# A change to a kernel

A Trainium2 kernel in raw Bass. Each change is traced through the code before it is run; then its result is given, and at the end why.

## The inputs

From the reference program:

~~~python
kernel_name = 'mk_adaln_ffn_d1_seqx_r8_7691d2'
~~~

The reference program's inputs, by name, type and shape:

~~~text
x: float32 [16, 128, 256]
cond_2048: float32 [16, 256]
L0_cond_Wq: float32 [128, 128]
L0_cond_Wo: float32 [128, 128]
L0_ffn_up_weight: float32 [1024, 256]
L0_ffn_down_weight: float32 [256, 1024]
L0_ffn_up_scale: float32 [1024]
L0_ffn_down_scale: float32 [256]
L0_ffn_output_scale: float32 [1]
~~~

## The kernel

This version passes the check below. Parts that the changes do not touch are left out, as marked.

~~~python
from contextlib import ExitStack
import concourse.bass as bass
from concourse import mybir
F32 = mybir.dt.float32
F32R = mybir.dt.float32r
BF16 = mybir.dt.bfloat16
ACT = mybir.ActivationFunctionType
ALU = mybir.AluOpType
AX_X = mybir.AxisListType.X
B, D, T = 16, 128, 256
NH = 8
# ... lines 12 to 17 stand in the diff
SCALE = DK ** -0.5
NEG = -1e30 / SCALE
BLOCKS = 2 * T // 32
RING = 4
ROW_MID, ROW_HI, ROW_R, ROW_LO, ROW_NEG = 0, DK, 2 * DK, 2 * DK + 1, 3 * DK + 1
ROWS = 3 * DK + 2
K_MASKED = 6 * DK + 1
K_ALL = K_MASKED + 2
class Slot:
    def __init__(self, turn, j):
        self.turn, self.j = turn, j
        self.b = turn * RING + (2 + j)
        self.odd = j % 2 == 1
        self.pair = turn * 2 + j // 2
        self.pair_buf = (j // 2) % 2
    def batch(self, d):
        n = 2 + self.j + d
# ... lines 35 to 41 stand in the diff
            return ctx.enter_context(nc.sbuf_tensor(name, shape, dt))
        def pb(name):
# ... lines 44 to 51 stand in the diff
        wo_pad = sb("wo_pad", [P, 2, D])
        up_raw = sb("up_raw", [P, TT, HID])
        down_raw = sb("down_raw", [P, HT, T])
        up_sign = sb("up_sign", [P, TT, HID], F32R)
        down_sign = sb("down_sign", [P, HT, T], F32R)
        up_sc = sb("up_sc", [P, HT])
        down_sc = sb("down_sc", [P, T])
        out_sc = sb("out_sc", [P, 1])
        out_scale = sb("out_scale", [P, T])
        ident = sb("ident", [P, P], BF16)
        mask16 = sb("mask16", [B, T])
        r16 = sb("r16", [B, T], BF16)
        neg16 = sb("neg16", [B, T], BF16)
        x_masked = [sb(f"x_masked{i}", [P, T]) for i in range(2)]
        x_copy = [sb(f"x_copy{i}", [P, T]) for i in range(2)]
        q_parts = [sb(f"q_parts{i}", [P, 3, T], BF16) for i in range(2)]
        q_rest = sb("q_rest", [P, T])
        key_stack = [sb(f"key_stack{i}", [P, NH, T], BF16) for i in range(RING)]
        query_stack = [sb(f"query_stack{i}", [P, NH, T], BF16) for i in range(RING)]
        v_ones = [sb(f"v_ones{i}", [P, TT, NH, 32]) for i in range(RING)]
        maxima = sb("maxima", [P, 2, HALF, TT])
        neg_max = sb("neg_max", [P, 2, 2, HALF * TT], BF16)
        neg_max_rows = [sb(f"neg_max_rows{i}", [2 * HALF * TT, P], BF16) for i in range(2)]
        probs = sb("probs", [P, NH, TT * T])
        turned_context = sb("turned_context", [P, 2 * T])
        inverse_sums = sb("inverse_sums", [P, BLOCKS])
        normal_context = sb("normal_context", [P, 2 * T])
        context = sb("context", [P, 2, T])
# ... lines 80 to 82 left out
        hid_hi = sb("hid_hi", [P, HT, 2 * D], F32R)
        hid_lo = sb("hid_lo", [P, HT, 2 * D], F32R)
        ps_exp = [pb(f"ps_exp{i}") for i in range(2)]
        ps_max = [pb(f"ps_max{i}") for i in range(2)]
        ps_ctx = pb("ps_ctx")
        ps_proj = pb("ps_proj")
        ps_up = pb("ps_up")
        ps_down = pb("ps_down")
        ps_neg_max = ps_proj[0:2 * HALF * TT, 0:P // 2].bitcast(BF16)
        weights_loaded, wo_loaded = sem("weights_loaded"), sem("wo_loaded")
        x_first, x_rest = sem("x_first"), sem("x_rest")
        mask_loaded, mask_stored = sem("mask_loaded"), sem("mask_stored")
        ffn_loaded, scales_loaded = sem("ffn_loaded"), sem("scales_loaded")
        parts_stored = sem("parts_stored")
        stack_loaded = [sem(f"stack_loaded{i}") for i in range(RING)]
        max_loaded = [sem(f"max_loaded{i}") for i in range(2)]
# ... lines 99 to 107 stand in the diff
        q_hi_done, v_done, max_copied = sem("q_hi_done"), sem("v_done"), sem("max_copied")
        exp_done, o_hi_done, relu_done = sem("exp_done"), sem("o_hi_done"), sem("relu_done")
        mask_rows_made = sem("mask_rows_made")
        scale_made = sem("scale_made")
        q_rest_done, q_mid_done, q_lo_done = sem("q_rest_done"), sem("q_mid_done"), sem("q_lo_done")
        maxed, max_hi_done, max_split = sem("maxed"), sem("max_hi_done"), sem("max_split")
        context_turned, inverted, normalised = sem("context_turned"), sem("inverted"), sem("normalised")
        context_done, o_lo_done = sem("context_done"), sem("o_lo_done")
        hid_hi_done, scaled = sem("hid_hi_done"), sem("scaled")
        block = ctx.enter_context(nc.Block())
# ... lines 118 to 129 stand in the diff
            def load_parts(b, r):
                def rows(at, n, twice=False):
                    src = parts[b, at:at + n, :]
                    if twice:
                        src = bass.AP(src.tensor, src.offset, [[0, 2], [NH * T, n], [1, NH * T]])
                    return src
                key, query, done = key_stack[r], query_stack[r], stack_loaded[r]
                sp.dma_start(key[0:2 * DK, :, :], rows(ROW_MID, DK, True)).then_inc(done, 16)
                sp.dma_start(query[0:4 * DK, :, :], rows(ROW_MID, 2 * DK, True)).then_inc(done, 16)
                sp.dma_start(key[2 * DK:4 * DK, :, :], rows(ROW_HI, DK, True)).then_inc(done, 16)
                sp.dma_start(key[4 * DK:5 * DK, :, :], rows(ROW_HI, DK)).then_inc(done, 16)
                sp.dma_start(query[4 * DK:5 * DK, :, :], rows(ROW_LO, DK)).then_inc(done, 16)
                sp.dma_start(key[5 * DK:K_MASKED, :, :], rows(ROW_LO, DK + 1)).then_inc(done, 16)
                sp.dma_start(query[5 * DK:K_MASKED, :, :], rows(ROW_HI, DK + 1)).then_inc(done, 16)
            def store_parts(b, i):
                dst = parts[b, 0:2 * DK, :].rearrange("(s d) (h t) -> (d h) s t", s=2, h=NH)
                sp.wait_ge(q_hi_done, b + 1)
                sp.wait_ge(q_mid_done, b + 1)
                sp.dma_start(dst, q_parts[i][:, 0:2, :]).then_inc(parts_stored, 16)
# ... lines 149 to 177 stand in the diff
                    sp.dma_start(wo_pad[32 * j:32 * j + DK, :, :],
                                 wo_t.rearrange("(g j d) o -> j d g o", g=2, j=HALF)[j]).then_inc(wo_loaded, 16)
                sp.dma_start(up_raw[:, :, :], up_t.rearrange("(k p) n -> p k n", p=P)).then_inc(ffn_loaded, 16)
                sp.dma_start(down_raw[:, :, :], down_t.rearrange("(k p) n -> p k n", p=P)).then_inc(ffn_loaded, 16)
# ... lines 182 to 203 stand in the diff
                store_out(B // 2 - 1)
                sp.wait_ge(out_stored, 16 * (B // 2))
# ... lines 206 to 225 stand in the diff
                                        ALU.subtract).then_inc(hid_lo_done, 1)
            def residual(pair):
# ... lines 228 to 241 stand in the diff
                for t in range(HT):
                    hid_low(B // 2 - 1, t)
                residual(B // 2 - 1)
# ... lines 245 to 260 stand in the diff
                if not (isinstance(b, int) and b == 0 and h < 2):
                    pe.wait_ge(maxed, b * NH + (h - 1))
                for t in range(TT):
                    mm = nc.tensor.matmul(ps_max[h % 2][:, t * T:(t + 1) * T],
                                          query_stack[r][0:K_MASKED, h, t * P:(t + 1) * P],
                                          key_stack[r][0:K_MASKED, h, :], start=True, stop=True)
                mm.then_inc(max_scored, 1)
            def score_exp(b, r, h):
                if h % HALF == 0:
                    pe.wait_ge(max_loaded[h // HALF], b * 16 + 16)
                if not (isinstance(b, int) and b == 0 and h < 2):
                    pe.wait_ge(exp_done, b * NH + (h - 1))
                for t in range(TT):
                    mm = nc.tensor.matmul(ps_exp[h % 2][:, t * T:(t + 1) * T],
                                          key_stack[r][0:K_ALL, h, t * P:(t + 1) * P],
                                          query_stack[r][0:K_ALL, h, :], start=True, stop=True)
                mm.then_inc(exp_scored, 1)
            def turn_maxima(b, half):
                pe.wait_ge(max_split, b * 2 + (half + 1))
                if half == 1:
                    pe.wait_ge(max_copied, b * 2 + 1)
                nc.tensor.transpose(ps_neg_max, neg_max[:, half, :, :].rearrange("p s c -> p (s c)"),
                                    ident[:, :]).then_inc(max_turned, 1)
            def attend(b, r, half):
                pe.wait_ge(exp_done, b * NH + (half + 1) * HALF)
                if half == 0:
                    pe.wait_ge(v_done, b + 1)
                for t in range(TT):
                    for j in range(HALF):
                        h = half * HALF + j
                        mm = nc.tensor.matmul(ps_ctx[32 * j:32 * j + 32, half * T:(half + 1) * T],
                                              v_ones[r][:, t, h, :], probs[:, h, t * T:(t + 1) * T],
                                              start=t == 0, stop=t == TT - 1)
                mm.then_inc(attended, 1)
            def project_out(b):
                pe.wait_ge(context_done, b + 1)
                for t in range(TT):
                    for g in range(2):
                        mm = nc.tensor.matmul(ps_ctx[:, t * D:(t + 1) * D], context[:, g, t * P:(t + 1) * P],
                                              wo_pad[:, g, :], start=g == 0, stop=g == 1)
                mm.then_inc(out_projected, 1)
            def up(pair, i, t):
                if t == 0:
                    pe.wait_ge(o_lo_done, pair * 2 + 2)
                else:
                    pe.wait_ge(relu_done, pair * HT + t)
                for n, (k, part) in enumerate((k, part) for k in range(TT) for part in (o_hi, o_lo)):
                    mm = nc.tensor.matmul(ps_up[:, 0:2 * D], up_sign[:, k, t * P:(t + 1) * P],
                                          part[i][:, k, :, :].rearrange("p b s -> p (b s)"),
                                          start=n == 0, stop=n == 2 * TT - 1)
                mm.then_inc(up_done, 1)
            def down(pair, bi, t):
                if bi == 0:
                    pe.wait_ge(hid_lo_done, pair * HT + (t + 1))
                for part in (hid_hi, hid_lo):
                    mm = nc.tensor.matmul(ps_down[:, bi * T:(bi + 1) * T], part[:, t, bi * D:(bi + 1) * D],
                                          down_sign[:, t, :], start=t == 0 and part is hid_hi,
                                          stop=t == HT - 1 and part is hid_lo)
                if bi == 1 and t == HT - 1:
# ... lines 320 to 367 stand in the diff
                for t in range(HT):
                    up(B // 2 - 1, 1, t)
                for bi in range(2):
                    for t in range(HT):
                        down(B // 2 - 1, bi, t)
# ... lines 373 to 385 stand in the diff
            def exps(b, h):
                act.wait_ge(exp_scored, b * NH + (h + 1))
                if h % HALF == 0 and not (isinstance(b, int) and b == 0):
                    act.wait_ge(attended, b * 2 + (h // HALF - 1))
                nc.scalar.activation(probs[:, h, :], ps_exp[h % 2][:, :], ACT.Exp, scale=SCALE).then_inc(exp_done, 1)
            def o_high(b, pair_buf, bi):
                act.wait_ge(out_projected, b + 1)
                nc.scalar.copy(o_hi[pair_buf][:, :, bi, :],
                               ps_ctx[:, 0:T].rearrange("p (t d) -> p t d", t=TT)).then_inc(o_hi_done, 1)
            def relu(pair, t):
# ... lines 396 to 474 stand in the diff
                                        ps_ctx[:, 0:T].rearrange("p (t d) -> p t d", t=TT),
                                        o_hi[pair_buf][:, :, bi, :], ALU.subtract).then_inc(o_lo_done, 1)
            def hid_high(pair, t):
                dve.wait_ge(relu_done, pair * HT + (t + 1))
                nc.vector.tensor_copy(hid_hi[:, t, :], hidden[:, t, :]).then_inc(hid_hi_done, 1)
            def scale_out(pair):
                dve.wait_ge(down_done, pair + 1)
                nc.vector.tensor_tensor(out_all[:, bass.ds(pair * 2, 2), :],
                                        ps_down[:, :].rearrange("p (b t) -> p b t", b=2),
                                        out_scale[:, :].rearrange("p (a t) -> p a t", a=1).broadcast_to([P, 2, T]),
                                        ALU.mult).then_inc(scaled, 1)
            def first():
                dve.wait_ge(mask_loaded, 16)
                nc.vector.tensor_copy(r16[:, :], mask16[:, :])
# ... lines 489 to 535 stand in the diff
                scale_out(B // 2 - 1)
            pipeline(dve, first, slot, last)
def kernel(x, cond_2048, L0_cond_Wq, L0_cond_Wo, L0_ffn_up_weight, L0_ffn_down_weight, L0_ffn_up_scale,
           L0_ffn_down_scale, L0_ffn_output_scale):
    import numpy as np
    import concourse.bacc as bacc
    from concourse import mybir as mb
    from concourse.bass_utils import run_bass_kernel_spmd
    nc = bacc.Bacc("TRN2", target_bir_lowering=False, num_devices=1)
    wq_t = np.asarray(L0_cond_Wq).T
    laid = {
        "x": np.asarray(x),
        "mask": np.asarray(cond_2048),
        "wq_by_head": wq_t,
        "wq_by_dim": wq_t.reshape(D, NH, DK).transpose(0, 2, 1).reshape(D, D),
        "wo_t": np.asarray(L0_cond_Wo).T,
# ... lines 552 to 563 left out
~~~

## The check

Each version is built for the chip and then run in the instruction-level simulator with its race detector on. The run must end, and the outputs must be finite and agree with the reference within bounds. A version can fail by a data race, a semaphore race, a deadlock, NaN or inf, wrong values, a read of memory that it has not written, or a refusal by the build. The simulator fills memory that was never written with NaN and refuses most reads of bytes that still belong to an earlier tile.

## Change 1, to the kernel above

~~~diff
--- before.py
+++ after.py
@@ -12,6 +12,7 @@
 DK = D // NH
 HID = 1024
 P = 128
+UP_FROM = 5
 TT = T // P
 HT = HID // P
 HALF = NH // 2
@@ -35,7 +36,7 @@
         return self.turn * RING + n, n % RING, self.turn + n // RING
 def attention_ffn(nc, x, mask, wq_by_head, wq_by_dim, wo_t, up_t, down_t, up_scale, down_scale,
                   output_scale, out):
-    parts = nc.dram_tensor("parts_dram", (B, ROWS, NH * T), BF16, kind="Internal").ap()
+    parts = nc.dram_tensor("parts_dram", (B + 1, ROWS, NH * T), BF16, kind="Internal").ap()
     ctx = ExitStack()
     with ctx:
         def sb(name, shape, dt=F32):
@@ -44,8 +45,8 @@
             return ctx.enter_context(nc.psum_tensor(name, [P, 512], F32))
         def sem(name):
             return ctx.enter_context(nc.semaphore(name))
-        x_all = sb("x_all", [P, B, T])
-        mask_all = sb("mask_all", [P, B, T])
+        x_all = sb("x_all", [P, B + 1, T])
+        mask_all = sb("mask_all", [P, B + 1, T])
         out_all = sb("out_all", [P, B, T])
         wq_h = sb("wq_h", [P, D])
         wq_d = sb("wq_d", [P, D])
@@ -99,9 +100,10 @@
         out_stored = sem("out_stored")
         zeroed, constants_set = sem("zeroed"), sem("constants_set")
         ident_zeroed, ident_made = sem("ident_zeroed"), sem("ident_made")
-        x_masked_ready, x_prepared = sem("x_masked_ready"), sem("x_prepared")
+        x_masked_ready, x_copied = sem("x_masked_ready"), sem("x_copied")
         hid_lo_done, out_ready = sem("hid_lo_done"), sem("out_ready")
-        projected, max_scored, exp_scored = sem("projected"), sem("max_scored"), sem("exp_scored")
+        q_projected, v_projected = sem("q_projected"), sem("v_projected")
+        max_scored, exp_scored = sem("max_scored"), sem("exp_scored")
         max_turned, attended, out_projected = sem("max_turned"), sem("attended"), sem("out_projected")
         up_done, down_done = sem("up_done"), sem("down_done")
         signs_made = sem("signs_made")
@@ -118,12 +120,12 @@
         def pipeline(engine, first, slot, last):
             first()
             for j in (-2, -1):
-                slot(Slot(0, j), attends_before=j == -1, ffn=False, ahead1=True, ahead2=True)
+                slot(Slot(0, j), before=j == -1, ffn=False, ahead1=True, ahead2=True, ahead3=True)
             with engine.Fori(0, (B - RING) // RING) as turn:
                 for j in range(RING):
-                    slot(Slot(turn, j), attends_before=True, ffn=True, ahead1=True, ahead2=True)
+                    slot(Slot(turn, j), before=True, ffn=True, ahead1=True, ahead2=True, ahead3=True)
             for j in (0, 1):
-                slot(Slot((B - RING) // RING, j), attends_before=True, ffn=True, ahead1=j == 0, ahead2=False)
+                slot(Slot((B - RING) // RING, j), before=True, ffn=True, ahead1=j == 0, ahead2=False, ahead3=False)
             last()
         @block.sync
         def _(sp):
@@ -149,29 +151,30 @@
                 dst = parts[b, ROW_LO:ROW_LO + DK, :].rearrange("d (h t) -> (d h) t", h=NH)
                 sp.wait_ge(q_lo_done, b + 1)
                 sp.dma_start(dst, q_parts[i][:, 2, :]).then_inc(parts_stored, 16)
-            def load_maxima(b, r, half):
-                sp.wait_ge(max_copied, b * 2 + (half + 1))
-                sp.dma_start(query_stack[r][K_MASKED:K_ALL, half * HALF:(half + 1) * HALF, :],
-                             neg_max_rows[half][:, :]).then_inc(max_loaded[half], 16)
             def first():
                 sp.dma_start(x_all[:, 0:2, :], x[0:2].rearrange("b p t -> p b t")).then_inc(x_first, 16)
                 sp.dma_start(mask_all[:, 0:2, :], mask[0:2, :].partition_broadcast(P)).then_inc(x_first, 16)
+                sp.dma_start(wq_d[:, :], wq_by_dim).then_inc(weights_loaded, 16)
                 sp.dma_start(mask16[:, :], mask).then_inc(mask_loaded, 16)
                 sp.dma_start(wq_h[:, :], wq_by_head).then_inc(weights_loaded, 16)
-                sp.dma_start(wq_d[:, :], wq_by_dim).then_inc(weights_loaded, 16)
                 sp.wait_ge(mask_rows_made, 1)
                 for row, rows in ((ROW_R, r16), (ROW_NEG, neg16)):
-                    for h in range(NH):
-                        sp.dma_start(parts[:, row, h * T:(h + 1) * T], rows[:, :]).then_inc(mask_stored, 16)
-                sp.wait_ge(mask_stored, 2 * NH * 16)
-                for b in range(2):
-                    store_parts(b, b)
-                    sp.wait_ge(parts_stored, 32 * (b + 1))
-                    if b == 0:
-                        sp.wait_ge(constants_set, 1)
-                    load_parts(b, b)
+                    src = rows[:, :].rearrange("b (a t) -> b a t", a=1).broadcast_to([B, NH, T])
+                    sp.dma_start(parts[0:B, row, :].rearrange("b (h t) -> b h t", h=NH), src).then_inc(mask_stored, 16)
+                store_parts(0, 0)
                 sp.dma_start(x_all[:, 2:B, :], x[2:B].rearrange("b p t -> p b t")).then_inc(x_rest, 16)
+                sp.wait_ge(mask_stored, 2 * 16)
+                sp.wait_ge(constants_set, 1)
+                sp.wait_ge(parts_stored, 32)
+                load_parts(0, 0)
+                store_parts(1, 1)
                 sp.dma_start(mask_all[:, 2:B, :], mask[2:B, :].partition_broadcast(P)).then_inc(x_rest, 16)
+                sp.dma_start(x_all[:, B, :], x[0]).then_inc(x_rest, 16)
+                sp.dma_start(mask_all[:, B, :], mask[0, :].partition_broadcast(P)).then_inc(x_rest, 16)
+                sp.wait_ge(parts_stored, 64)
+                sp.wait_ge(constants_set, 2)
+                load_parts(1, 1)
+                store_parts(2, 0)
                 load_maxima(0, 0, 0)
                 sp.wait_ge(zeroed, 1)
                 for j in range(HALF):
@@ -182,22 +185,28 @@
                 sp.dma_start(up_sc[:, :], up_scale).then_inc(scales_loaded, 16)
                 sp.dma_start(down_sc[:, :], down_scale.partition_broadcast(P)).then_inc(scales_loaded, 16)
                 sp.dma_start(out_sc[:, :], output_scale.partition_broadcast(P)).then_inc(scales_loaded, 16)
+                sp.wait_ge(constants_set, RING)
+            def load_maxima(b, r, half):
+                sp.wait_ge(max_copied, b * 2 + (half + 1))
+                sp.dma_start(query_stack[r][K_MASKED:K_ALL, half * HALF:(half + 1) * HALF, :],
+                             neg_max_rows[half][:, :]).then_inc(max_loaded[half], 16)
             def store_out(pair):
                 sp.wait_ge(out_ready, pair + 1)
                 sp.dma_start(out[bass.ds(pair * 2, 2)].rearrange("b p t -> p b t"),
                              out_all[:, bass.ds(pair * 2, 2), :]).then_inc(out_stored, 16)
-            def slot(s, attends_before, ffn, ahead1, ahead2):
+            def slot(s, before, ffn, ahead1, ahead2, ahead3):
                 b, r, _ = s.batch(0)
                 load_maxima(b, r, 1)
                 if ahead2:
                     b2, r2, _ = s.batch(2)
-                    store_parts(b2, r2 % 2)
+                    sp.wait_ge(parts_stored, b2 * 32 + 32)
+                    load_parts(b2, r2)
+                if ahead3:
+                    b3, r3, _ = s.batch(3)
+                    store_parts(b3, r3 % 2)
                 if ahead1:
                     b1, r1, _ = s.batch(1)
                     load_maxima(b1, r1, 0)
-                if ahead2:
-                    sp.wait_ge(parts_stored, b2 * 32 + 32)
-                    load_parts(b2, r2)
                 if ffn and s.odd:
                     store_out(s.pair)
             def last():
@@ -206,20 +215,25 @@
             pipeline(sp, first, slot, last)
         @block.gpsimd
         def _(pool):
-            def prepare(b, i):
+            def mask_x(b, i):
                 nc.gpsimd.tensor_tensor(x_masked[i][:, :], x_all[:, b, :], mask_all[:, b, :],
                                         ALU.mult).then_inc(x_masked_ready, 1)
-                nc.gpsimd.tensor_copy(x_copy[i][:, :], x_all[:, b, :]).then_inc(x_prepared, 1)
+            def copy_x(b, i):
+                nc.gpsimd.tensor_copy(x_copy[i][:, :], x_all[:, b, :]).then_inc(x_copied, 1)
             def first():
                 pool.wait_ge(x_first, 32)
-                for b in range(2):
-                    prepare(b, b)
+                mask_x(0, 0)
+                mask_x(1, 1)
+                copy_x(0, 0)
+                copy_x(1, 1)
                 nc.gpsimd.memset(ident[:, :], 0.0).then_inc(ident_zeroed, 1)
                 pool.wait_ge(ident_zeroed, 1)
                 nc.gpsimd.affine_select(out=ident[:, :], in_=ident[:, :], compare_op=ALU.not_equal, fill=1.0,
                                         base=0, pattern=[[-1, P]], channel_multiplier=1).then_inc(ident_made, 1)
                 nc.gpsimd.memset(wo_pad[:, :, :], 0.0).then_inc(zeroed, 1)
-                pool.wait_ge(x_rest, 32)
+                pool.wait_ge(x_rest, 64)
+                pool.wait_ge(q_projected, 1)
+                mask_x(2, 0)
             def hid_low(pair, t):
                 pool.wait_ge(hid_hi_done, pair * HT + (t + 1))
                 nc.gpsimd.tensor_tensor(hid_lo[:, t, :], hidden[:, t, :], hid_hi[:, t, :],
@@ -228,14 +242,18 @@
                 pool.wait_ge(scaled, pair + 1)
                 o = out_all[:, bass.ds(pair * 2, 2), :]
                 nc.gpsimd.tensor_tensor(o, o, x_all[:, bass.ds(pair * 2, 2), :], ALU.add).then_inc(out_ready, 1)
-            def slot(s, attends_before, ffn, ahead1, ahead2):
-                if ahead2:
+            def slot(s, before, ffn, ahead1, ahead2, ahead3):
+                if ahead3:
                     b2, r2, _ = s.batch(2)
-                    pool.wait_ge(projected, b2 - 1)
-                    prepare(b2, r2 % 2)
+                    b3, r3, _ = s.batch(3)
+                    pool.wait_ge(v_projected, b2 - 1)
+                    pool.wait_ge(q_projected, b3 - 1)
+                    mask_x(b3, r3 % 2)
+                    copy_x(b2, r2 % 2)
                 if ffn:
-                    for t in range(HALF):
-                        hid_low(s.pair, t + (HALF if s.odd else 0))
+                    first_t = NH - UP_FROM - 1
+                    for t in range(first_t, HT) if s.odd else range(first_t):
+                        hid_low(s.pair, t)
                     if s.odd:
                         residual(s.pair)
             def last():
@@ -245,16 +263,20 @@
             pipeline(pool, first, slot, last)
         @block.tensor
         def _(pe):
-            def project(b, i, after_maxima):
+            def project_q(b, i, copied):
                 pe.wait_ge(x_masked_ready, b + 1)
-                if after_maxima is not None:
-                    pe.wait_ge(max_copied, after_maxima)
-                nc.tensor.matmul(ps_proj[:, 0:T], wq_d[:, :], x_masked[i][:, :], start=True, stop=True)
-                pe.wait_ge(x_prepared, b + 1)
+                if copied is not None:
+                    pe.wait_ge(max_copied, copied)
+                nc.tensor.matmul(ps_proj[:, 0:T], wq_d[:, :], x_masked[i][:, :],
+                                 start=True, stop=True).then_inc(q_projected, 1)
+            def project_v(b, i):
+                pe.wait_ge(x_copied, b + 1)
+                if not (isinstance(b, int) and b == 0):
+                    pe.wait_ge(v_done, b)
                 for t in range(TT):
-                    mm = nc.tensor.matmul(ps_proj[:, T + t * D:T + (t + 1) * D], x_copy[i][:, t * P:(t + 1) * P],
+                    mm = nc.tensor.matmul(ps_down[:, t * D:(t + 1) * D], x_copy[i][:, t * P:(t + 1) * P],
                                           wq_h[:, :], start=True, stop=True)
-                mm.then_inc(projected, 1)
+                mm.then_inc(v_projected, 1)
             def score_max(b, r, uses, h):
                 if h == 0:
                     pe.wait_ge(stack_loaded[r], uses * 112 + 112)
@@ -320,48 +342,62 @@
                     mm.then_inc(down_done, 1)
             def first():
                 pe.wait_ge(weights_loaded, 32)
-                project(0, 0, None)
+                project_q(0, 0, None)
                 pe.wait_ge(q_rest_done, 1)
-                project(1, 1, None)
+                project_q(1, 1, None)
+                project_v(0, 0)
+                project_v(1, 1)
+                pe.wait_ge(q_rest_done, 2)
+                project_q(2, 0, None)
                 pe.wait_ge(ident_made, 1)
                 for h in range(NH):
                     score_max(0, 0, 0, h)
                     if h == 5:
-                        pe.wait_ge(q_rest_done, 2)
+                        pe.wait_ge(q_rest_done, 3)
                         turn_maxima(0, 0)
-                pe.wait_ge(wo_loaded, 16 * HALF)
-                pe.wait_ge(signs_made, 2)
-            def slot(s, attends_before, ffn, ahead1, ahead2):
+            def slot(s, before, ffn, ahead1, ahead2, ahead3):
                 b, r, uses = s.batch(0)
+                if ahead1:
+                    b1, r1, uses1 = s.batch(1)
+                if ahead2:
+                    b2, r2, _ = s.batch(2)
+                    b3, r3, _ = s.batch(3)
                 for h in range(NH):
+                    score_exp(b, r, h)
+                    if ahead1:
+                        score_max(b1, r1, uses1, h)
                     if h == 0:
                         turn_maxima(b, 1)
-                    score_exp(b, r, h)
-                    if ahead1:
-                        b1, r1, uses1 = s.batch(1)
-                        score_max(b1, r1, uses1, h)
-                    if h == 0 and attends_before:
+                    if h == 0 and before:
                         attend(b - 1, (r - 1) % RING, 1)
-                    if h == 1 and ahead2:
-                        b2, r2, _ = s.batch(2)
-                        project(b2, r2 % 2, b * 2 + 2)
-                    if h == 2 and attends_before:
+                    if h == 2 and ahead3:
+                        project_q(b3, r3 % 2, b * 2 + 2)
+                    if h == 3 and before:
+                        if isinstance(b, int) and b == 1:
+                            pe.wait_ge(wo_loaded, 16 * HALF)
                         project_out(b - 1)
+                    if h == 3 and ahead2:
+                        project_v(b2, r2 % 2)
+                    if h == 4 and ahead1:
+                        if ahead3:
+                            pe.wait_ge(q_rest_done, b3 + 1)
+                        turn_maxima(b1, 0)
                     if h == 5:
-                        if attends_before:
+                        if before:
                             pe.wait_ge(o_lo_done, b)
                         attend(b, r, 0)
-                    if h == 6 and ahead1:
-                        if ahead2:
-                            pe.wait_ge(q_rest_done, b2 + 1)
-                        turn_maxima(b1, 0)
-                    if ffn and not s.odd and h >= 4:
-                        up(s.pair, s.pair_buf, h - 4)
-                    if ffn and s.odd and h < 4:
-                        up(s.pair, s.pair_buf, h + 4)
-                    if ffn and s.odd and h >= 4:
-                        for t in range(4):
-                            down(s.pair, (h - 4) // 2, (h % 2) * 4 + t)
+                    if ffn and not s.odd and h >= UP_FROM:
+                        up(s.pair, s.pair_buf, h - UP_FROM)
+                    if ffn and s.odd and h < UP_FROM:
+                        up(s.pair, s.pair_buf, h + NH - UP_FROM)
+                    if ffn and s.odd and h >= UP_FROM:
+                        if h == UP_FROM and ahead2:
+                            pe.wait_ge(v_done, b2 + 1)
+                        n = 2 * HT // (NH - UP_FROM)
+                        for i in range((h - UP_FROM) * n, (h - UP_FROM + 1) * n if h < NH - 1 else 2 * HT):
+                            down(s.pair, i // HT, i % HT)
+                if isinstance(b, int) and b == 1:
+                    pe.wait_ge(signs_made, 2)
             def last():
                 attend(B - 1, (B - 1) % RING, 1)
                 project_out(B - 1)
@@ -373,13 +409,15 @@
             pipeline(pe, first, slot, last)
         @block.scalar
         def _(act):
-            def split_projection(b, i, r):
-                act.wait_ge(projected, b + 1)
+            def q_high(b, i):
+                act.wait_ge(q_projected, b + 1)
                 if not (isinstance(b, int) and b < 2):
                     act.wait_ge(parts_stored, (b - 1) * 32)
                 nc.scalar.copy(q_parts[i][:, 1, :], ps_proj[:, 0:T]).then_inc(q_hi_done, 1)
+            def values(b, r):
+                act.wait_ge(v_projected, b + 1)
                 nc.scalar.copy(v_ones[r][:, :, :, 0:DK],
-                               ps_proj[:, T:2 * T].rearrange("p (t h d) -> p t h d", t=TT, h=NH)).then_inc(v_done, 1)
+                               ps_down[:, 0:T].rearrange("p (t h d) -> p t h d", t=TT, h=NH)).then_inc(v_done, 1)
             def copy_maxima(b, half):
                 act.wait_ge(max_turned, b * 2 + (half + 1))
                 nc.scalar.copy(neg_max_rows[half][:, :], ps_neg_max).then_inc(max_copied, 1)
@@ -396,79 +434,95 @@
                 act.wait_ge(up_done, pair * HT + (t + 1))
                 nc.scalar.activation(hidden[:, t, :], ps_up[:, 0:2 * D], ACT.Relu,
                                      scale=up_sc[:, t:t + 1]).then_inc(relu_done, 1)
-            def slot(s, attends_before, ffn, ahead1, ahead2):
+            def slot(s, before, ffn, ahead1, ahead2, ahead3):
                 b, r, _ = s.batch(0)
                 for h in range(NH):
+                    exps(b, h)
                     if h == 0:
                         copy_maxima(b, 1)
-                    exps(b, h)
-                    if h == 2 and ahead2:
+                    if h == 2 and ahead3:
+                        b3, r3, _ = s.batch(3)
+                        q_high(b3, r3 % 2)
+                    if h == 3 and before:
+                        o_high(b - 1, ((r - 1) % RING) // 2, (r - 1) % 2)
+                    if h == 3 and ahead2:
                         b2, r2, _ = s.batch(2)
-                        split_projection(b2, r2 % 2, r2)
-                    if h == 3 and attends_before:
-                        o_high(b - 1, ((r - 1) % RING) // 2, (r - 1) % 2)
-                    if h == 6 and ahead1:
+                        values(b2, r2)
+                    if h == 4 and ahead1:
                         copy_maxima(s.batch(1)[0], 0)
-                    if ffn and not s.odd and h >= 4:
-                        relu(s.pair, h - 4)
-                    if ffn and s.odd and h < 4:
-                        relu(s.pair, h + 4)
+                    if ffn and not s.odd and h >= UP_FROM:
+                        relu(s.pair, h - UP_FROM)
+                    if ffn and s.odd and h < UP_FROM:
+                        relu(s.pair, h + NH - UP_FROM)
+                    if isinstance(b, int) and b == 0 and h == 4:
+                        act.wait_ge(ffn_loaded, 32)
+                        nc.scalar.sign(up_sign[:, :, :], up_raw[:, :, :]).then_inc(signs_made, 1)
+                    if isinstance(b, int) and b == 1 and h == 4:
+                        nc.scalar.sign(down_sign[:, :, :], down_raw[:, :, :]).then_inc(signs_made, 1)
+                        act.wait_ge(scales_loaded, 48)
             def last():
                 o_high(B - 1, 1, 1)
                 for t in range(HT):
                     relu(B // 2 - 1, t)
             def first():
-                for b in range(2):
-                    split_projection(b, b, b)
+                q_high(0, 0)
+                q_high(1, 1)
+                values(0, 0)
+                values(1, 1)
+                q_high(2, 0)
                 copy_maxima(0, 0)
-                act.wait_ge(ffn_loaded, 32)
-                nc.scalar.sign(up_sign[:, :, :], up_raw[:, :, :]).then_inc(signs_made, 1)
-                nc.scalar.sign(down_sign[:, :, :], down_raw[:, :, :]).then_inc(signs_made, 1)
-                act.wait_ge(scales_loaded, 48)
             pipeline(act, first, slot, last)
         @block.vector
         def _(dve):
-            def split_projection(b, i):
-                if not (isinstance(b, int) and b == 0):
-                    dve.wait_ge(q_lo_done, b)
-                dve.wait_ge(v_done, b + 1)
-                dve.wait_ge(q_hi_done, b + 1)
-                nc.vector.tensor_tensor(q_rest[:, :], ps_proj[:, 0:T], q_parts[i][:, 1, :],
-                                        ALU.subtract).then_inc(q_rest_done, 1)
-                dve.wait_ge(q_rest_done, b + 1)
-                nc.vector.tensor_copy(q_parts[i][:, 0, :], q_rest[:, :]).then_inc(q_mid_done, 1)
-                dve.wait_ge(q_mid_done, b + 1)
-                nc.vector.tensor_tensor(q_parts[i][:, 2, :], q_rest[:, :], q_parts[i][:, 0, :],
-                                        ALU.subtract).then_inc(q_lo_done, 1)
+            def split_projection(b, i, steps=(0, 1, 2)):
+                if 0 in steps:
+                    if not (isinstance(b, int) and b == 0):
+                        dve.wait_ge(q_lo_done, b)
+                    dve.wait_ge(q_hi_done, b + 1)
+                    nc.vector.tensor_tensor(q_rest[:, :], ps_proj[:, 0:T], q_parts[i][:, 1, :],
+                                            ALU.subtract).then_inc(q_rest_done, 1)
+                if 1 in steps:
+                    dve.wait_ge(q_rest_done, b + 1)
+                    nc.vector.tensor_copy(q_parts[i][:, 0, :], q_rest[:, :]).then_inc(q_mid_done, 1)
+                if 2 in steps:
+                    dve.wait_ge(q_mid_done, b + 1)
+                    nc.vector.tensor_tensor(q_parts[i][:, 2, :], q_rest[:, :], q_parts[i][:, 0, :],
+                                            ALU.subtract).then_inc(q_lo_done, 1)
             def maximum(b, h):
                 dve.wait_ge(max_scored, b * NH + (h + 1))
                 nc.vector.reduce_max(maxima[:, h // HALF, h % HALF, :],
                                      ps_max[h % 2][:, :].rearrange("p (t k) -> p t k", t=TT),
                                      AX_X).then_inc(maxed, 1)
-            def split_maxima(b, half):
+            def split_maxima(b, half, part):
                 m = maxima[:, half, :, :].rearrange("p h t -> p (h t)")
-                dve.wait_ge(maxed, b * NH + (half + 1) * HALF)
-                nc.vector.tensor_scalar(neg_max[:, half, 0, :], m, -1.0, None, ALU.mult).then_inc(max_hi_done, 1)
-                dve.wait_ge(max_hi_done, b * 2 + (half + 1))
-                nc.vector.scalar_tensor_tensor(out=neg_max[:, half, 1, :], in0=m, scalar=-1.0,
-                                               in1=neg_max[:, half, 0, :], op0=ALU.mult,
-                                               op1=ALU.subtract).then_inc(max_split, 1)
-            def normalise(b):
+                if part == 0:
+                    dve.wait_ge(maxed, b * NH + (half + 1) * HALF)
+                    nc.vector.tensor_scalar(neg_max[:, half, 0, :], m, -1.0, None, ALU.mult).then_inc(max_hi_done, 1)
+                else:
+                    dve.wait_ge(max_hi_done, b * 2 + (half + 1))
+                    nc.vector.scalar_tensor_tensor(out=neg_max[:, half, 1, :], in0=m, scalar=-1.0,
+                                                   in1=neg_max[:, half, 0, :], op0=ALU.mult,
+                                                   op1=ALU.subtract).then_inc(max_split, 1)
+            def normalise(b, step):
                 turned = turned_context[:, :].rearrange("p (n c) -> p n c", c=32)
-                dve.wait_ge(attended, b * 2 + 2)
-                nc.vector.transpose(turned_context[:, :], ps_ctx[:, :]).then_inc(context_turned, 1)
-                dve.wait_ge(context_turned, b + 1)
-                nc.vector.reciprocal(inverse_sums[:, :], turned[:, :, DK]).then_inc(inverted, 1)
-                dve.wait_ge(inverted, b + 1)
-                if not (isinstance(b, int) and b == 0):
-                    dve.wait_ge(context_done, b)
-                nc.vector.tensor_tensor(normal_context[:, :].rearrange("p (n c) -> p n c", c=32)[:, :, 0:DK],
-                                        turned[:, :, 0:DK],
-                                        inverse_sums[:, :].rearrange("p (n a) -> p n a", a=1).broadcast_to(
-                                            [P, BLOCKS, DK]), ALU.mult).then_inc(normalised, 1)
-                dve.wait_ge(normalised, b + 1)
-                nc.vector.transpose(context[:, :, :].rearrange("p g t -> p (g t)"),
-                                    normal_context[:, :]).then_inc(context_done, 1)
+                if step == 0:
+                    dve.wait_ge(attended, b * 2 + 2)
+                    nc.vector.transpose(turned_context[:, :], ps_ctx[:, :]).then_inc(context_turned, 1)
+                if step == 1:
+                    dve.wait_ge(context_turned, b + 1)
+                    nc.vector.reciprocal(inverse_sums[:, :], turned[:, :, DK]).then_inc(inverted, 1)
+                if step == 2:
+                    dve.wait_ge(inverted, b + 1)
+                    if not (isinstance(b, int) and b == 0):
+                        dve.wait_ge(context_done, b)
+                    nc.vector.tensor_tensor(normal_context[:, :].rearrange("p (n c) -> p n c", c=32)[:, :, 0:DK],
+                                            turned[:, :, 0:DK],
+                                            inverse_sums[:, :].rearrange("p (n a) -> p n a", a=1).broadcast_to(
+                                                [P, BLOCKS, DK]), ALU.mult).then_inc(normalised, 1)
+                if step == 3:
+                    dve.wait_ge(normalised, b + 1)
+                    nc.vector.transpose(context[:, :, :].rearrange("p g t -> p (g t)"),
+                                        normal_context[:, :]).then_inc(context_done, 1)
             def o_low(b, pair_buf, bi):
                 dve.wait_ge(o_hi_done, b + 1)
                 nc.vector.tensor_tensor(o_lo[pair_buf][:, :, bi, :],
@@ -489,47 +543,59 @@
                 nc.vector.tensor_scalar(neg16[:, :], mask16[:, :], -NEG, NEG, ALU.mult,
                                         ALU.add).then_inc(mask_rows_made, 1)
                 for r in range(RING):
-                    one = nc.vector.memset(key_stack[r][6 * DK:K_ALL, :, :], 1.0)
-                for i in range(RING):
-                    one = nc.vector.memset(v_ones[i][:, :, :, DK:2 * DK], 1.0)
+                    nc.vector.memset(key_stack[r][6 * DK:K_ALL, :, :], 1.0).then_inc(constants_set, 1)
+                    if r == 0:
+                        split_projection(0, 0)
+                        split_projection(1, 1)
+                    if r == 1:
+                        for v in v_ones:
+                            nc.vector.memset(v[:, :, :, DK:2 * DK], 1.0)
+                        split_projection(2, 0)
                 nc.vector.memset(normal_context[:, :], 0.0)
-                one.then_inc(constants_set, 1)
-                for b in range(2):
-                    split_projection(b, b)
                 for h in range(NH):
                     maximum(0, h)
-                    if h == HALF - 1:
-                        split_maxima(0, 0)
-                split_maxima(0, 1)
-                dve.wait_ge(scales_loaded, 48)
-                nc.vector.tensor_scalar(out_scale[:, :], down_sc[:, :], out_sc[:, 0:1], None,
-                                        ALU.mult).then_inc(scale_made, 1)
-                dve.wait_ge(scale_made, 1)
-            def slot(s, attends_before, ffn, ahead1, ahead2):
+                    if h % HALF == HALF - 1:
+                        for part in range(2):
+                            split_maxima(0, h // HALF, part)
+            def slot(s, before, ffn, ahead1, ahead2, ahead3):
                 b, r, _ = s.batch(0)
+                b1 = s.batch(1)[0]
                 for h in range(NH):
+                    if h == 1 and before:
+                        normalise(b - 1, 1)
                     if ahead1:
-                        b1 = s.batch(1)[0]
                         maximum(b1, h)
-                        if h == HALF - 1:
-                            split_maxima(b1, 0)
-                        if h == NH - 1:
-                            split_maxima(b1, 1)
-                    if h == 1 and attends_before:
-                        normalise(b - 1)
-                    if h == 2 and ahead2:
-                        b2, r2, _ = s.batch(2)
-                        split_projection(b2, r2 % 2)
-                    if h == 3 and attends_before:
+                    if h == 0 and before:
+                        normalise(b - 1, 0)
+                    if h == 1 and before:
+                        normalise(b - 1, 2)
+                    if ffn and s.odd and h < UP_FROM:
+                        hid_high(s.pair, h + NH - 1 - UP_FROM)
+                    if h == 1 and before:
+                        normalise(b - 1, 3)
+                    if ahead1 and h % HALF == HALF - 1:
+                        split_maxima(b1, h // HALF, 0)
+                    if h in (2, 3, 4) and ahead3:
+                        b3, r3, _ = s.batch(3)
+                        split_projection(b3, r3 % 2, (h - 2,))
+                    if ffn and not s.odd and h > UP_FROM:
+                        hid_high(s.pair, h - 1 - UP_FROM)
+                    if ahead1 and h % HALF == HALF - 1:
+                        split_maxima(b1, h // HALF, 1)
+                    if h == 3 and before:
                         o_low(b - 1, ((r - 1) % RING) // 2, (r - 1) % 2)
-                    if ffn and not s.odd and h >= 4:
-                        hid_high(s.pair, h - 4)
-                    if ffn and s.odd and h < 4:
-                        hid_high(s.pair, h + 4)
+                    if ffn and s.odd and h == UP_FROM - 1:
+                        hid_high(s.pair, HT - 1)
+                if isinstance(b, int) and b == 0:
+                    dve.wait_ge(scales_loaded, 48)
+                    nc.vector.tensor_scalar(out_scale[:, :], down_sc[:, :], out_sc[:, 0:1], None,
+                                            ALU.mult).then_inc(scale_made, 1)
+                    dve.wait_ge(scale_made, 1)
                 if ffn and s.odd:
                     scale_out(s.pair)
             def last():
-                normalise(B - 1)
+                for step in range(4):
+                    normalise(B - 1, step)
                 o_low(B - 1, 1, 1)
                 for t in range(HT):
                     hid_high(B // 2 - 1, t)
~~~

### Trace

1. Hunks in order.
 - UP_FROM = 5. `parts`, `x_all` and `mask_all` grow to B + 1 batches. New semaphores are `x_copied`, `q_projected` and `v_projected`.
 - `pipeline` gains `ahead3`, true for b = 0..13.
 - SP: the mask rows go out as two broadcast DMAs, the preloads are reordered, and each slot loads parts b+2 and then stores parts b+3.
 - Pool: `mask_x` (b+3) and `copy_x` (b+2) are split; `hid_low` ranges change.
 - PE: q goes to ps_proj, v to ps_down[:, 0:256]; slot order changes.
 - ACT: `q_high`, `values`, and signs moved into slots 0 and 1.
 - DVE: projection, maxima and normalise are cut into steps; `constants_set` counts 4.

2. Space. The two grown tensors add 2 KiB per partition. The visible allocations, with o_hi/o_lo/hidden inferred from their uses, come to about 191 KiB, against roughly 208 KiB usable. There is room.

3. Does batch 16 index out of bounds? Slot b=13 has b3=16. `mask_x(16)` reads x_all[:, 16], filled by `x_all[:, B, :], x[0]` and its mask twin. Four x_rest DMAs make 64, and Pool waits for 64. `store_parts(16)` lands in parts[16], which exists and is never loaded. Its last DMA is not awaited by SP, but nothing reads or rewrites its bytes. In bounds and written.

4. Startup, SP. `constants_set` 1 covers key_stack[0] partitions 96..98 before `load_parts(0,0)` overwrites row 96; 2 covers stack 1; RING covers stacks 2 and 3 before slot 0. Mask rows 32 and 49 are disjoint from the q rows 0..31 and 33..48, and `mask_stored` 32 equals two DMAs, awaited before the load. `parts_stored`: batch 0 gives 32, awaited before batch 1 is issued; 64 is awaited before batch 2. No wait can be met by a mixture.

5. Startup cycle? PE: project_q(0), q_rest_done 1, project_q(1), project_v(0), project_v(1) after v_done 1, q_rest_done 2, project_q(2).
 ACT: q_high 0 and 1, values 0 and 1, q_high(2), matching. DVE does split 0 and 1 after the first key memset, and split 2 after the second. project_q(2) needs x_masked_ready 3, so x_rest 64, issued after `store_parts(1,1)`, which needs only split 1. No loop. x_masked[0] is reused after `q_projected` 1; q_parts[0] after `parts_stored` 32.

6. v_ones memsets carry no increment. Who orders them for `attend`? They precede split 2 on DVE, whose q_rest_done 3 PE awaits in `first`. The Trainium skill describes the VectorE queue as strict FIFO; it also warns that FIFO alone does not secure a same-engine read-after-write, but here PE reads much later, after further DVE semaphores (max_split, maxed). ACT writes only columns 0:16 and the memset 16:32.

7. ps_down now has two uses. Odd slot b=3: project_v(5) at h=3, values(5) on ACT, then `pe.wait_ge(v_done, b2 + 1)` = 6 before down at h=5. Covered.
 Even slot b=4: project_v(6) must not overwrite pair 0 before `scale_out(0)` reads it, and its only own waits are x_copied 7 and v_done 6. Does x_copied 7 imply the read? `copy_x(6)` is issued in Pool slot 4, after `residual(0)` in slot 3 waited `scaled` 1. So it does.
 Slot 15 does not have that `pe.wait_ge(v_done, b2 + 1)`, but slot 13 already waited for 16. In `last`, down(7) waits hid_lo_done, which Pool produces after `residual(6)`.

8. ps_proj shares q with ps_neg_max. In slot b, turn(b,1) waits max_copied 2b+1, and project_q(b+3) waits 2b+2. ACT reads, then DVE after q_hi_done; turn(b+1,0) at h=4 waits q_rest_done b+4.
 At b=14 there is no q wait and turn(15,0) has no max_copied wait. Just before it, score_exp(14,4) waits max_loaded[1], whose DMA follows max_copied 30. That closes the bank in the tail too.

9. Ring reuse. load_parts(b+2) overwrites the stack of b-2. SP first awaits max_copied 2b+2, from a turn in PE slot b, later than every matmul of slot b-2; the skill says matmuls complete in program order. values(b+2) follows project_v in slot b, after attend(b-2,1) of slot b-1. v_projected b+1 guards x_copy for copy_x(b+2); q_projected b+2 guards x_masked for b+3.

10. Slot cycle, b=3. PE h=0: score_exp(3,0) needs load_maxima(3,0), from SP slot 2; score_max(4,0) needs load_parts(4), also SP slot 2. Then turn(3,1), attend(2,1).
 ACT: exps(3,0), copy, with attended 5 from slot 2.
 DVE: maximum, transpose on attended 6; at h=1 steps 1, 2, 3 give context_done 3, and project_out(2) takes it at h=3.
 h=2: project_q(6), q_high, split step 0. h=3: maxima split, then PE turns at h=4. SP reaches load_maxima(4,0) after q_lo_done 7, from DVE h=4. PE h=4 needs only load_maxima(3,1), first in the SP slot. No wait points forward.

11. FFN indices. Even slot: up and relu 0,1,2; hid_high 0,1; Pool range(2). Odd slot: up and relu 3..7 at h=0..4; hid_high 2..6, plus 7 at h=4; Pool 2..7. Every t appears once, in order. down: n = 16 // 3 = 5, giving i 0..4, 5..9, 10..15, all 16, with the bi=0 group finished before bi=1's start clears the bank bits.
 o_high in slot 3 writes buffer 1 while up reads buffer 0.

12. Moved waits. wo_loaded 64 is awaited before project_out(0) in slot 1. signs_made 2 closes slot 1, before up(0) in slot 2. scales_loaded 48 is awaited on ACT in slot 1 and on DVE in slot 0. ps_ctx: project_out waits context_done, and attend(b,0) waits o_lo_done b. neg_max is rewritten only after max_scored of later PE work. Normalise steps keep their waits when other DVE work sits between them.

13. Weighing. Nothing followed led to a failure. The riskiest new access is project_v into ps_down in even slots, closed by residual's `pool.wait_ge(scaled, pair + 1)` ahead of `copy_x`. Residual doubt lies in the unincremented v_ones memsets and the unawaited batch-16 store. The forecast is a pass.

Verdict before the run: it passes the check (chance of passing: 85 in 100).

### Result

The version passed the check.

## Why change 1 passed

A near version deadlocked:

~~~text
DeadlockException: Deadlock detected!
simulate(): machine quiescent with 7 timeline(s) still parked — deadlock:
  Core 0: PE waits for PL, PL waits for DVE, DVE waits for ACT, ACT waits for PE.
  The program has branches, so an instruction said to be still to come may never run.
  Core 0: PE is stuck at I-1011 (EventSemaphore, just before kernel.py:259): x_masked_ready (Sem120) is 6 and must be >= 7. PL I-356 (TensorTensor, kernel.py:209) adds 1 on each pass of its loop, and PL is stuck in that loop at I-393; 3 more instructions would add to it.
[cut]
~~~

From that version to this one (the hunks that bear on the fault; 12 others are left out):

~~~diff
--- before.py
+++ after.py
@@ -13,5 +13,5 @@
 HID = 1024
 P = 128
-UP_FROM = 6
+UP_FROM = 5
 TT = T // P
 HT = HID // P
@@ -242,6 +252,7 @@
                     copy_x(b2, r2 % 2)
                 if ffn:
-                    for t in range(HALF):
-                        hid_low(s.pair, t + (HALF if s.odd else 0))
+                    first_t = NH - UP_FROM - 1
+                    for t in range(first_t, HT) if s.odd else range(first_t):
+                        hid_low(s.pair, t)
                     if s.odd:
                         residual(s.pair)
@@ -353,24 +364,24 @@
                     b3, r3, _ = s.batch(3)
                 for h in range(NH):
-                    if h == 0:
-                        turn_maxima(b, 1)
                     score_exp(b, r, h)
                     if ahead1:
                         score_max(b1, r1, uses1, h)
+                    if h == 0:
+                        turn_maxima(b, 1)
                     if h == 0 and before:
                         attend(b - 1, (r - 1) % RING, 1)
                     if h == 2 and ahead3:
                         project_q(b3, r3 % 2, b * 2 + 2)
-                    if h == 3 and ahead2:
-                        project_v(b2, r2 % 2)
-                    if h == 4 and before:
+                    if h == 3 and before:
                         if isinstance(b, int) and b == 1:
                             pe.wait_ge(wo_loaded, 16 * HALF)
                         project_out(b - 1)
-                    if h == 5 and ahead1:
+                    if h == 3 and ahead2:
+                        project_v(b2, r2 % 2)
+                    if h == 4 and ahead1:
                         if ahead3:
                             pe.wait_ge(q_rest_done, b3 + 1)
                         turn_maxima(b1, 0)
-                    if h == 6:
+                    if h == 5:
                         if before:
                             pe.wait_ge(o_lo_done, b)
@@ -544,32 +555,34 @@
                 for h in range(NH):
                     maximum(0, h)
-                    if h == HALF - 1:
-                        split_maxima(0, 0)
-                split_maxima(0, 1)
+                    if h % HALF == HALF - 1:
+                        for part in range(2):
+                            split_maxima(0, h // HALF, part)
             def slot(s, before, ffn, ahead1, ahead2, ahead3):
                 b, r, _ = s.batch(0)
+                b1 = s.batch(1)[0]
                 for h in range(NH):
+                    if h == 1 and before:
+                        normalise(b - 1, 1)
                     if ahead1:
-                        b1 = s.batch(1)[0]
                         maximum(b1, h)
-                        if h == HALF - 1:
-                            split_maxima(b1, 0)
-                        if h == NH - 1:
-                            split_maxima(b1, 1)
+                    if h == 0 and before:
+                        normalise(b - 1, 0)
                     if h == 1 and before:
-                        normalise(b - 1, 0)
-                    if h == 2 and before:
-                        normalise(b - 1, 1)
+                        normalise(b - 1, 2)
+                    if ffn and s.odd and h < UP_FROM:
+                        hid_high(s.pair, h + NH - 1 - UP_FROM)
+                    if h == 1 and before:
+                        normalise(b - 1, 3)
+                    if ahead1 and h % HALF == HALF - 1:
+                        split_maxima(b1, h // HALF, 0)
                     if h in (2, 3, 4) and ahead3:
                         b3, r3, _ = s.batch(3)
                         split_projection(b3, r3 % 2, (h - 2,))
-                    if h == 3 and before:
-                        normalise(b - 1, 2)
-                    if h == 5 and before:
-                        o_low(b - 1, ((r - 1) % RING) // 2, (r - 1) % 2)
                     if ffn and not s.odd and h > UP_FROM:
                         hid_high(s.pair, h - 1 - UP_FROM)
-                    if ffn and s.odd and h < UP_FROM:
-                        hid_high(s.pair, h + NH - 1 - UP_FROM)
+                    if ahead1 and h % HALF == HALF - 1:
+                        split_maxima(b1, h // HALF, 1)
+                    if h == 3 and before:
+                        o_low(b - 1, ((r - 1) % RING) // 2, (r - 1) % 2)
                     if ffn and s.odd and h == UP_FROM - 1:
                         hid_high(s.pair, HT - 1)
~~~

The fragile place is the PE's `project_q(b3, r3 % 2, b * 2 + 2)` at h=2, which waits for Pool's `mask_x`. Pool reaches that only after the previous slot's `hid_low` calls.

The near version had `UP_FROM = 6` and gave Pool `range(HALF)` in every slot. In even slot b=2, Pool needs `hid_hi_done` 4. DVE's even slot makes only `hid_high(0)`, and t=3 falls in odd slot b=3 at h=2, behind `split_projection` step 0 in issue order. That step needs `q_hi_done` 7, so ACT's copy, so PE's batch 6 projection. PE needs `x_masked_ready` 7, which Pool adds after leaving slot 2. The message prints this cycle, PE to PL to DVE to ACT to PE, with the semaphore at 6. That the DVE wait is the projection step is likely, since its semaphore is not printed.

Here `first_t = NH - UP_FROM - 1` is 2. Pool's even slot takes t=0 and 1, exactly what DVE makes at h=6 and 7 of that slot, so Pool reaches `mask_x` without anything from the next slot. At each h of an odd slot DVE also now issues `hid_high` for t=2 to 6 ahead of that h's `split_projection` step; only t=7 still comes after it, at h=4.

The deciding rule comes from the code: in-order waits must not close a cycle.

On a chip. No chip run of this version is shown, and a pass in the simulator leaves that open.

The trace in hindsight. The forecast was right, but the deciding check is only partly made. Step 11 lists DVE's even `hid_high` 0,1 against Pool's `range(2)`, the match that matters. Step 10 walks PE, ACT, DVE and SP in slot 3 and concludes "No wait points forward" without following Pool's `x_masked_ready` 7.

Step 3 understates one point in "Its last DMA is not awaited by SP": the last wait is `b2 * 32 + 32` = 512 with b2=15, so both DMAs of batch 16 go unawaited, not only the last. Its claim that nothing reads or rewrites those bytes holds.

The pass settles, for the simulator, the doubts about the `v_ones` memsets and the batch 16 store. Step 2 inferred the shapes of left-out buffers.

To carry over. When work is moved between slots of a software pipeline, compare per slot what each consumer engine waits for with what its producer issues in that slot. Then follow any excess through the next slot's first waits, including the engine that feeds the look-ahead projection.
